# A change to a kernel

A Trainium2 kernel in raw Bass. Each change is traced through the code before it is run; then its result is given, and at the end why.

## The inputs

From the reference program:

~~~python
kernel_name = 'mk_xattn_ffn_d1_seqx_r2_95a615'
~~~

The reference program's inputs, by name, type and shape:

~~~text
x: float32 [1, 4096, 512]
ctx_1024: float32 [1, 3202, 512]
L0_xattn_Wq: float32 [512, 512]
L0_xattn_bq: float32 [512]
L0_xattn_Wk: float32 [512, 512]
L0_xattn_bk: float32 [512]
L0_xattn_Wv: float32 [512, 512]
L0_xattn_bv: float32 [512]
L0_xattn_Wo: float32 [512, 512]
L0_xattn_bo: float32 [512]
L0_ffn_W_enc: float32 [512, 1024]
L0_ffn_b_enc: float32 [1024]
L0_ffn_W_s2c: float32 [1024, 64]
L0_ffn_b_s2c: float32 [64]
L0_ffn_Wr: float32 [64, 8]
L0_ffn_br: float32 [8]
L0_ffn_W1: float32 [8, 64, 512]
L0_ffn_b1: float32 [8, 512]
L0_ffn_W2: float32 [8, 512, 64]
L0_ffn_b2: float32 [8, 64]
L0_ffn_W_c2s: float32 [64, 1024]
L0_ffn_b_c2s: float32 [1024]
L0_ffn_W_dec: float32 [1024, 512]
L0_ffn_b_dec: float32 [512]
L0_ffn_ln_g: float32 [512]
L0_ffn_ln_b: float32 [512]
~~~

## The kernel

This version passes the check below. Parts that the changes do not touch are left out, as marked.

~~~python
from contextlib import ExitStack
import concourse.bass as bass
from concourse import mybir
F32 = mybir.dt.float32
F32R = mybir.dt.float32r
BF16 = mybir.dt.bfloat16
ALU = mybir.AluOpType
ACT = mybir.ActivationFunctionType
AX_X = mybir.AxisListType.X
P = 128
BLK = 512
NQ = 4096
# ... lines 13 to 16 left out
H = 16
HD = 32
HG = P // HD
NG = H // HG
SCALE = HD ** -0.5
EPS = 1e-5
QB = NQ // BLK
# ... lines 24 to 28 left out
FC = FH // P
# ... lines 30 to 35 left out
def reach(eng, sem, n):
    if not isinstance(n, int) or n > 0:
        eng.wait_ge(sem, n)
# ... lines 39 to 42 left out
class Tools:
    def __init__(self, nc, ctx):
        self.nc, self.ctx = nc, ctx
    def sb(self, name, shape, dt=F32):
        return self.ctx.enter_context(self.nc.sbuf_tensor(name, shape, dt))
    def banks(self, n, name):
        return [self.ctx.enter_context(self.nc.psum_tensor(f"{name}{i}", [P, BLK], F32)) for i in range(n)]
    def sem(self, name):
        return self.ctx.enter_context(self.nc.semaphore(name))
def project_keys_values(nc, ctxT, wkT, wvT, bk, bv, kT_hi, kT_lo, v_dram, k_stored, v_stored, load_ahead):
    ctx = ExitStack()
    with ctx:
# ... lines 55 to 64 left out
        bank = t.banks(4, "kv_bank")
# ... lines 66 to 73 left out
        bank_free = t.sem("kv_bank_free")
        JOBS = 2 * DC
        PAIRS = (KB - 1) // 2
        assert KB == 2 * PAIRS + 1
        N_LAST = KT * P - (KB - 1) * BLK
        assert N_LAST == 2 * P
# ... lines 80 to 86 left out
        with nc.Block() as block:
            @block.sync
            def _(sp):
# ... lines 90 to 101 left out
            def _(pool):
                pool.dma_start(bk_col[:, :], bk).then_inc(bias_loaded, 16)
                pool.dma_start(bv_all[:, :], bv.partition_broadcast(P)).then_inc(bias_loaded, 16)
                def store(b, u, before, more):
                    n = BLK if more else N_LAST
                    cols = bass.ds(b * BLK, n)
                    pool.wait_ge(bank_free, 4 + JOBS * b + DC)
                    pool.dma_start(kT_hi[:, cols].rearrange("(c p) n -> p c n", p=P), as_f32(k_hi[:, u, :, 0:n])).then_inc(k_stored[u], 16)
                    pool.dma_start(kT_lo[:, cols].rearrange("(c p) n -> p c n", p=P), as_f32(k_lo[:, u, :, 0:n])).then_inc(k_stored[u], 16)
                    pool.wait_ge(bank_free, 4 + JOBS * b + DC + n // P)
# ... lines 112 to 114 left out
            def _(act):
                for w, hi in enumerate((wk_hi, wv_hi)):
# ... lines 117 to 122 left out
                def body(b, u, before, more):
                    for n in range(DC):
# ... lines 125 to 129 left out
                        act.activation(k_hi[:, u, n, 0:w], bank[n][:, 0:w], ACT.Identity, bias=bk_col[:, n:n + 1]).then_inc(k_hi_ready, 1)
# ... lines 131 to 136 left out
            def _(dve):
                dve.sem_inc(bank_free, 4)
                for w, (hi, lo) in enumerate(((wk_hi, wk_lo), (wv_hi, wv_lo))):
# ... lines 140 to 145 left out
                def body(b, u, before, more):
                    dve.wait_ge(bias_loaded, 32)
                    for n in range(DC):
                        dve.wait_ge(k_hi_ready, DC * b + n + 1)
                        w = BLK if more else N_LAST
                        dve.scalar_tensor_tensor(k_lo[:, u, n, 0:w], bank[n][:, 0:w], bk_col[:, n:n + 1], as_f32(k_hi[:, u, n, 0:w]),
                                                 ALU.add, ALU.subtract).then_inc(bank_free, 1)
                    for n in range(DC if more else N_LAST // P):
# ... lines 154 to 156 left out
                        dve.tensor_tensor(v_out[:, u, n], bank[n][:, :], bv_all[:, :], ALU.add).then_inc(bank_free, 1)
# ... lines 158 to 163 left out
            def _(pe):
                pe.wait_ge(w_lo_ready, 1)
                def body(b, u, before, more):
                    pe.wait_ge(c_lo_ready, DC * (b + 1))
                    w = BLK if more else N_LAST
                    for n in range(JOBS if more else DC + N_LAST // P):
                        pe.wait_ge(bank_free, JOBS * b + n + 1)
                        if n == DC:
                            pe.wait_ge(w_lo_ready, 2)
                        first = True
                        for c in range(DC):
# ... lines 175 to 182 left out
                            for k, (lhsT, rhs) in enumerate(terms):
                                out = bank[n % DC][:, 0:w] if n < DC else bank[n % DC][:, :]
                                mm = pe.matmul(out, lhsT, rhs, start=first, stop=(c == DC - 1 and k == 2))
                                first = False
                        mm.then_inc(job_done, 1)
                blocks(pe, body)
def project_queries(nc, x, bq, ident, neg_half, eps, qT_hi, qT_lo, w_in, x_first, first_loaded, q_stored, fill_rows, spread_rows, load_first):
    ctx = ExitStack()
    with ctx:
# ... lines 192 to 203 left out
        bank = t.banks(4, "q_bank")
# ... lines 205 to 226 left out
        with nc.Block() as block:
            @block.sync
            def _(sp):
# ... lines 230 to 236 left out
                def first(b, u, before):
                    spread_rows(sp)
                blocks(sp, first, process)
            @block.gpsimd
            def _(pool):
# ... lines 242 to 256 left out
            def _(act):
# ... lines 258 to 264 left out
                def process(b, u, before, prepare_next):
                    for n in range(DC):
# ... lines 267 to 272 left out
                        act.activation(q_hi[:, u, n], bank[n][:, :], ACT.Identity, bias=bq_col[:, n:n + 1]).then_inc(q_hi_ready, 1)
                blocks(act, prepare, process)
            @block.vector
            def _(dve):
# ... lines 277 to 291 left out
                def q_low(b, u, n):
                    dve.wait_ge(q_hi_ready, DC * b + n + 1)
                    dve.scalar_tensor_tensor(q_lo[:, u, n], bank[n][:, :], bq_col[:, n:n + 1], as_f32(q_hi[:, u, n]),
                                             ALU.add, ALU.subtract).then_inc(q_lo_ready, 1)
                def first(b, u, before):
# ... lines 297 to 316 left out
                blocks(dve, first, process)
            @block.tensor
            def _(pe):
# ... lines 320 to 326 left out
                def process(b, u, before, prepare_next):
                    for n in range(DC):
# ... lines 329 to 334 left out
                        for c in range(DC):
                            cols = slice(n * P, (n + 1) * P)
                            for k, (w, xx) in enumerate(((wq_hi, xT_hi), (wq_hi, xT_lo), (wq_lo, xT_hi))):
                                mm = pe.matmul(bank[n][:, :], w[:, c, cols], xx[:, u, c],
# ... lines 339 to 341 left out
R_HI, R_MID, R_LO, R_MAX = 0, HD, 2 * HD, 3 * HD
R_END = R_MAX + 2 * HG
SLOTS = 6
QBUFS = 4
K_RING = 8
CHAINS = 2
S_RING, M_BANKS = 3, 4
def key_tiles(j):
    return min(4 * j + 4, KT)
def key_chunks(j):
    return min(j + 1, KB)
STEPS = [(j, kt) for j in range(QB) for kt in range(key_tiles(j))]
ST = len(STEPS)
FIRST_STEP = [STEPS.index((j, 0)) for j in range(QB)] + [ST]
ALL_STEPS = [(g, s, j, kt) for g in range(NG) for s, (j, kt) in enumerate(STEPS)]
assert all(key_tiles(j) % 2 == 0 for j in range(QB))
# ... lines 358 to 365 left out
def adder(j, kt):
    if kt > 4 * j or kt == KT - 1:
        return "matmul"
    return "transfer" if j and kt % 5 in (2, 4) and kt <= key_tiles(j) - 4 else "pool"
def pool_adds(j, kt):
    return adder(j, kt) == "pool" and (kt != 0 or j == 0)
def chain(j, kt):
    return sum(adder(j, k) == "transfer" for k in range(kt)) % CHAINS
def moves(j, kt, c):
    return adder(j, kt) == "transfer" and chain(j, kt) == c
def starts_chain(j, kt):
    return sum(adder(j, k) == "transfer" for k in range(kt)) < CHAINS
PO = sum(pool_adds(j, kt) for j, kt in STEPS)
PO_BEFORE = [sum(pool_adds(j, kt) for j, kt in STEPS[:s]) for s in range(ST + 1)]
# ... lines 380 to 386 stand in the diff
        for r in range(4):
            seen = min((4 * j + r + 1) * P, NK)
            for h in range(HG):
                n = min(BLK, seen - c * BLK)
                first_masked = (4 * j + r) * P - c * BLK
                masked = min(P, n - first_masked) if first_masked < n else 0
                units.append((r, h, c, n, first_masked, masked))
    return units
UNITS = [max_units(j) for j in range(QB)]
# ... lines 396 to 416 stand in the diff
def released(at, g, j, c):
    free = []
    if j >= QBUFS:
        free.append(ST * g + FIRST_STEP[j - QBUFS + 1])
    elif g > 0:
        free.append(ST * (g - 1) + FIRST_STEP[j + QBUFS + 1])
    if g > 0 and c > 0:
        free.append(ST * (g - 1) + FIRST_STEP[QB - 1] + min(4 * c, KT))
    elif g > 1:
        free.append(ST * (g - 1))
    return at[max(free) + 3][0] if free else 0
def wanted():
    at = work_axis()
    jobs = []
    for g in range(NG):
        for j in range(QB):
            for i, unit in enumerate(UNITS[j]):
                if (g or j) and i == ROWS_BEHIND:
                    before = (g, j - 1) if j else (g - 1, QB - 1)
                    start = ST * before[0] + FIRST_STEP[before[1]]
                    jobs.append((("rows", *before), 0, at[max(0, start - ROWS_EARLY)][0]))
                jobs.append((("unit", g, j, i), released(at, g, j, unit[2]), at[-1][-1]))
    last = at[ST * (NG - 1) + FIRST_STEP[QB - 1] - ROWS_EARLY][0]
    jobs[-1] = (jobs[-1][0], jobs[-1][1], last - 8)
    jobs.append((("rows", NG - 1, QB - 1), last - 1, last))
    lead = len(UNITS[0]) + ROWS_BEHIND + 1 + ROWS_BEHIND
    when, now = [], 0
    for n, (_, release, _) in enumerate(jobs[lead:], lead):
# ... lines 445 to 503 stand in the diff
    for row, src in ((R_HI, kT_hi), (R_MID, kT_hi), (R_LO, kT_lo)):
        sp.dma_start(as_f32(k_sb[row:row + HD, :, at:at + n]),
                     src[bass.ds(g * P, P), c * BLK:c * BLK + n].rearrange("(h d) n -> d h n", d=HD)
                     ).then_inc(k_loaded[at // BLK], 16)
def load_values(sp, v_dram, v_sb, v_loaded, g, c):
    n = min(BLK, KT * P - c * BLK)
    sp.dma_start(v_sb[:, 4 * c:4 * c + n // P, :],
                 v_dram[c * BLK:c * BLK + n, bass.ds(g * P, P)].rearrange("(t p) n -> p t n", p=P)
                 ).then_inc(v_loaded[c], 16)
def attend(nc, qT_hi, qT_lo, kT_hi, kT_lo, v_dram, aT, ident_b, mask, maskT, load_weights, k_sb, v_sb, k_loaded, v_loaded,
           rows_spread, q_stored):
    ctx = ExitStack()
    with ctx:
        t = Tools(nc, ctx)
        q_sb = [t.sb(f"q_sb{i}", [P, HG, BLK], F32R) for i in range(QBUFS)]
        pT = t.sb("pT", [P, SLOTS, HG, BLK])
        ones = t.sb("ones", [P, HD])
        part_sum, moved_sum = t.sb("part_sum", [P, 2, HG, BLK]), t.sb("moved_sum", [P, CHAINS, HG, BLK])
        row_max = t.sb("row_max", [P, 2, 4, HG, KB])
        max_terms = t.sb("max_terms", [P, 4, HG, 2])
# ... lines 524 to 526 left out
        s_bank = t.banks(S_RING, "s_bank")
        m_bank = t.banks(M_BANKS, "m_bank")
# ... lines 529 to 536 left out
        s_done = t.sem("s_done")
        exp_done = t.sem("exp_done")
        p_used = t.sem("p_used")
        pool_added, moved = t.sem("pool_added"), [t.sem(f"moved_sum_added{c}") for c in range(CHAINS)]
# ... lines 541 to 543 left out
        TILES = HG * ST
        def slot(S):
            return S % SLOTS
        def units_through(g, j, i):
            return NU * g + UNITS_BEFORE[j] + i + 1
        with nc.Block() as block:
            @block.sync
            def _(sp):
# ... lines 552 to 560 left out
                def spread_rows(g, j):
                    hold(sp, row_copied, QB * g + j + 1, passed)
                    rows = q_sb[j % QBUFS][R_MAX:R_END]
                    sp.dma_start(as_f32(rows[:, 1:HG]),
                                 as_f32(rows[:, 0:1]).to_broadcast([R_END - R_MAX, HG - 1, BLK])).then_inc(max_rows[j % QBUFS], 16)
# ... lines 566 to 570 left out
                for p in FIRST_JOBS:
                    if BANK_JOBS[p][0] == "rows":
                        spread_rows(*BANK_JOBS[p][1:])
                for S, (g, s, j, kt) in enumerate(ALL_STEPS):
                    if kt == 0 and S:
                        hold(sp, s_done, HG * S, passed)
                        if j == 0:
                            load_q(g, QBUFS - 1)
                            if g < NG - 1:
                                load_k(g + 1, 0)
                            hold(sp, p_used, S, passed)
                            load_v(g, KB - 1)
                        elif j + QBUFS - 1 < QB:
                            if g == 0:
                                hold(sp, q_stored[(j + QBUFS - 1) % 2], 32 * ((j + QBUFS - 1) // 2 + 1), passed)
                            load_q(g, j + QBUFS - 1)
                        elif g < NG - 1:
                            load_q(g + 1, j + QBUFS - 1 - QB)
                    if j == QB - 1 and kt in range(4, KT, 4) and g < NG - 1:
                        hold(sp, s_done, HG * S, passed)
                        load_k(g + 1, kt // 4)
# ... lines 592 to 598 stand in the diff
            def _(pool):
                pool.memset(ones[:, :], 1.0).then_inc(const_ready, 1)
                pool.memset(neg_parts[:, :, :], 0.0).then_inc(const_ready, 1)
                pool.memset(max_terms[:, :, :, :], 0.0).then_inc(const_ready, 1)
                def move(S, g, s, j, kt):
                    c = chain(j, kt)
                    reach(pool, exp_done, HG * (S + 1))
                    if starts_chain(j, kt):
                        reach(pool, block_done, QB * g + (j if j > 1 else 0))
                        pool.dma_start(moved_sum[:, c], pT[:, slot(S)]).then_inc(moved[c], 16)
                    else:
                        reach(pool, moved[c], 16 * (TR[c] * g + TR_BEFORE[c][s]))
                        pool.dma_start(moved_sum[:, c], pT[:, slot(S)], accum_op=ALU.add).then_inc(moved[c], 16)
                def add(S, g, s, j, kt):
                    if kt == (1 if j else 0):
                        reach(pool, block_done, QB * g + j - 1)
                    reach(pool, exp_done, HG * (S + 1))
                    reach(pool, pool_added, PO * g + PO_BEFORE[s])
                    q0 = first_query(j, kt)
                    total = part_sum[:, j % 2, :, q0:]
                    if kt == 0:
                        pool.tensor_copy(total, pT[:, slot(S), :, q0:]).then_inc(pool_added, 1)
                    else:
                        pool.tensor_tensor(total, pT[:, slot(S - 1), :, q0:] if j and kt == 1 else total,
                                           pT[:, slot(S), :, q0:], ALU.add).then_inc(pool_added, 1)
# ... lines 624 to 627 left out
                for S, (g, s, j, kt) in enumerate(ALL_STEPS):
                    if adder(j, kt) == "transfer":
# ... lines 630 to 632 left out
                    if S - NORMALISE in SUMS_AT:
                        normalise(*SUMS_AT[S - NORMALISE])
                normalise(NG - 1, QB - 1)
            @block.scalar
            def _(act):
                def copy_block(g, j):
                    reach(act, p_used, ST * g + FIRST_STEP[j + 1])
                    reach(act, a_stored[j % 2], 16 * (QB // 2 * g + j // 2))
                    act.activation(o_sb[:, j % 2], o_bank[:, :], ACT.Copy).then_inc(o_copied, 1)
# ... lines 642 to 644 left out
                def max_to_rows(p, g, j):
                    reach(act, maxT_done, QB * g + j + 1)
                    q_rows = q_sb[j % QBUFS][R_MAX:R_END]
                    act.activation(q_rows[:, 0], m_bank[p % M_BANKS][R_MAX:R_END, :], ACT.Copy).then_inc(row_copied, 1)
                def rows_among(places):
                    for p in places:
                        if BANK_JOBS[p][0] == "rows":
                            max_to_rows(p, *BANK_JOBS[p][1:])
                def reuse_slot(n):
                    if n < 0:
                        return
                    g, s, j, kt = ALL_STEPS[n]
                    reach(act, p_used, n + 1)
                    if adder(j, kt) == "transfer":
                        c = chain(j, kt)
                        reach(act, moved[c], 16 * (TR[c] * g + TR_BEFORE[c][s + 1]))
                    elif adder(j, kt) == "pool":
                        reach(act, pool_added, PO * g + PO_BEFORE[s + 1 + (kt == 0)])
                    else:
                        reach(act, block_done, QB * g + j + 1)
                rows_among(FIRST_JOBS)
# ... lines 666 to 681 stand in the diff
                    act.wait_ge(a_stored[i], 16 * NG * QB // 2)
            @block.vector
            def _(dve):
                dve.wait_ge(const_ready, 3)
                def take_max(p, g, j, i):
                    r, h, c, n, _, _ = UNITS[j][i]
                    reach(dve, unit_done, units_through(g, j, i))
                    dve.tensor_reduce(row_max[:, j % 2, r, h, c:c + 1], m_bank[p % M_BANKS][:, 0:n], AX_X, ALU.max
                                      ).then_inc(unit_max, 1)
                    if i == len(UNITS[j]) - 1:
                        negate(g, j)
                def negate(g, j):
                    n = QB * g + j
                    blocks = row_max[:, j % 2, :, :, 0:key_chunks(j)]
                    reach(dve, unit_max, units_through(g, j, len(UNITS[j]) - 1))
# ... lines 697 to 703 left out
                    with nc.allow_low_precision(reason="the second part of a split into two bf16 parts"):
                        dve.tensor_reduce(neg_parts[:, :, R_MAX + 1:R_END:2], max_terms[:, :, :, :], AX_X, ALU.add, negate=True
                                          ).then_inc(neg_ready, 1)
                def take_denominators(p, g, j):
                    reach(dve, block_done, QB * g + j + 1)
                    reach(dve, a_ready, QB * g + j)
                    dve.transpose(den[:, :], m_bank[p % M_BANKS][:, :]).then_inc(den_taken, 1)
# ... lines 711 to 713 left out
                    dve.reciprocal(rden_col[:, :], den[:, 0:BLK:HD]).then_inc(rden_col_ready, 1)
                def spread(g, j):
                    reach(dve, rden_col_ready, QB * g + j + 1)
                    dve.transpose(den[:, :], rden_col[:, :].unsqueeze(2).to_broadcast([P, BLK // HD, HD])).then_inc(rden_ready, 1)
                def consume(places):
                    for p in places:
                        if BANK_JOBS[p][0] == "unit":
                            take_max(p, *BANK_JOBS[p][1:])
                        elif BANK_JOBS[p][0] == "denominators":
                            take_denominators(p, *BANK_JOBS[p][1:])
# ... lines 724 to 730 stand in the diff
                        spread(*SUMS_AT[S - SPREAD])
                consume([len(BANK_JOBS) - 1])
                invert(NG - 1, QB - 1)
                spread(NG - 1, QB - 1)
            @block.tensor
            def _(pe):
                pe.wait_ge(const_ready, 3)
                pe.wait_ge(rows_spread, 16 * HG)
                def bank_free(p):
                    if p < M_BANKS:
                        return
                    kind, g, j, *i = BANK_JOBS[p - M_BANKS]
                    if kind == "unit":
                        reach(pe, unit_max, units_through(g, j, *i))
                    elif kind == "rows":
                        reach(pe, row_copied, QB * g + j + 1)
                    else:
                        reach(pe, den_taken, QB * g + j + 1)
                def job(p):
                    kind, *which = BANK_JOBS[p]
                    if kind == "unit":
                        unit(p, *which)
                    elif kind == "rows":
                        transpose_max(p, *which)
                    else:
                        denominators(p, *which)
                def unit(p, g, j, i):
                    r, h, c, n, first_masked, masked = UNITS[j][i]
                    if i == 0:
                        reach(pe, q_loaded[j % QBUFS], 48 * (QB // QBUFS * g + j // QBUFS + 1))
                    if c == j and r == 0 and h == 0:
                        reach(pe, k_loaded[key_slot(g, c) // BLK], 48 * ((KB * g + c) // K_RING + 1))
                    bank_free(p)
                    at = key_slot(g, c)
                    out = m_bank[p % M_BANKS]
                    mm = pe.matmul(out[:, 0:n], q_sb[j % QBUFS][0:R_MAX, h, r * P:(r + 1) * P], k_sb[0:R_MAX, h, at:at + n],
                                   start=True, stop=not masked)
                    if masked:
                        mm = pe.matmul(out[:, first_masked:n], ident_b[:, :], mask[:, 0:masked], start=False, stop=True)
                    mm.then_inc(unit_done, 1)
                def transpose_max(p, g, j):
                    reach(pe, neg_ready, 2 * (QB * g + j + 1))
                    bank_free(p)
                    for r in range(4):
                        mm = pe.matmul(m_bank[p % M_BANKS][0:R_END, r * P:(r + 1) * P], neg_parts[:, r], ident_b[:, :],
                                       start=True, stop=True)
                    mm.then_inc(maxT_done, 1)
                def denominators(p, g, j):
                    reach(pe, pool_added, PO * g + PO_BEFORE[FIRST_STEP[j + 1]])
                    for c in range(CHAINS) if j else ():
                        reach(pe, moved[c], 16 * (TR[c] * g + TR_BEFORE[c][FIRST_STEP[j + 1]]))
                    bank_free(p)
                    out = [m_bank[p % M_BANKS][h * HD:(h + 1) * HD, :] for h in range(HG)]
                    end = key_tiles(j) - 1
                    for h in range(HG):
                        pe.matmul(out[h], ones[:, :], part_sum[:, j % 2, h], start=True, stop=False)
                    for c in range(CHAINS) if j else ():
                        for h in range(HG):
                            pe.matmul(out[h], ones[:, :], moved_sum[:, c, h], start=False, stop=False)
                    for kt in range(end + 1):
                        if adder(j, kt) == "matmul":
                            q0, rows = first_query(j, kt), key_rows(kt)
                            for h in range(HG):
                                mm = pe.matmul(out[h][:, q0:], ones[0:rows, :], pT[0:rows, slot(ST * g + FIRST_STEP[j] + kt), h, q0:],
                                               start=False, stop=kt == end)
                    mm.then_inc(block_done, 1)
                def scores(S, h):
                    g, s, j, kt = ALL_STEPS[S]
                    q0 = first_query(j, kt)
                    if h == 0 and kt == 0:
                        reach(pe, max_rows[j % QBUFS], 16 * (QB // QBUFS * g + j // QBUFS + 1))
                    n = HG * S + h
                    reach(pe, exp_done, max(0, n - S_RING + 1))
                    out = s_bank[n % S_RING]
                    at = key_column(g, kt)
                    mm = pe.matmul(out[:, q0:], k_sb[0:R_END, h, at:at + P], q_sb[j % QBUFS][0:R_END, h, q0:],
                                   start=True, stop=kt < 4 * j)
                    if kt >= 4 * j:
                        mm = pe.matmul(out[:, q0:q0 + P], ident_b[:, :], maskT[:, :], start=False, stop=True)
                    mm.then_inc(s_done, 1)
                def weigh_values(S):
                    g, s, j, kt = ALL_STEPS[S]
                    q0, rows = first_query(j, kt), key_rows(kt)
                    reach(pe, exp_done, HG * (S + 1))
                    if kt % 4 == 0 and kt // 4 == j:
                        reach(pe, v_loaded[j], 16 * (g + 1))
                    if kt == 0:
                        reach(pe, o_copied, QB * g + j)
                    for h in range(HG):
                        mm = pe.matmul(o_bank[h * HD:(h + 1) * HD, q0:], v_sb[0:rows, kt, h * HD:(h + 1) * HD],
                                       pT[0:rows, slot(S), h, q0:], start=kt == 0, stop=kt == key_tiles(j) - 1)
                    mm.then_inc(p_used, 1)
# ... lines 823 to 838 stand in the diff
    with ctx:
        t = Tools(nc, ctx)
        bo_all = t.sb("bo_all", [P, D])
        a_in = t.sb("a_in", [P, 2, DC, BLK])
        a_hi, a_lo = t.sb("a_hi", [P, 2, DC, BLK], F32R), t.sb("a_lo", [P, 2, DC, BLK], F32R)
        x_in = t.sb("o_x_in", [P, 2, 4, D])
        x1 = t.sb("x1", [P, 4, D])
        xn = t.sb("o_xn", [P, 2, 4, D])
        stats = t.sb("o_stats", [P, 2, 4, 6])
# ... lines 848 to 851 left out
        bank, tbank = t.banks(4, "o_job_bank"), t.banks(4, "o_tbank")
# ... lines 853 to 883 left out
        assert len(later_weights) == len(PIECE_AFTER)
        def nothing(b, u, before):
            pass
        with nc.Block() as block:
            @block.sync
            def _(sp):
                def load_piece(n):
                    hold(sp, w_lo_ready, n + 1, passed)
                    stage, src, _, _ = later_weights[n]
                    sp.dma_start(stage, src).then_inc(piece_loaded, 16)
                sp.dma_start(bo_all[:, :], bo.partition_broadcast(P)).then_inc(bias_loaded, 16)
                def store(b, u, before):
                    rows = bass.ds(b * BLK, BLK)
                    hold(sp, x1_ready, 4 * (b + 1), passed)
                    sp.dma_start(x1_dram[rows, :].rearrange("(t p) n -> p t n", p=P), x1[:, :, :]).then_inc(x1_stored, 16)
# ... lines 899 to 919 left out
            def _(act):
# ... lines 921 to 927 left out
                def copy_t(b, u, before):
# ... lines 929 to 932 left out
                    if isinstance(b, int) and b in PIECE_AFTER:
                        n = PIECE_AFTER.index(b)
                        act.wait_ge(piece_loaded, 16 * (n + 1))
                        stage, _, hi, _ = later_weights[n]
# ... lines 937 to 939 left out
            def _(pool):
# ... lines 941 to 955 left out
            def _(dve):
                dve.wait_ge(w_hi_ready, 1)
                dve.tensor_tensor(wo[:, DC:2 * DC, :], raw[:, :, :], as_f32(wo[:, 0:DC, :]), ALU.subtract).then_inc(w_lo_ready, 1)
                def residual(b, u, before):
                    reach(dve, xn_ready, 4 * b)
                    reach(dve, x1_stored, 16 * b)
                    for k in range(4):
                        dve.wait_ge(job_done, 4 * b + k + 1)
                        dve.wait_ge(xb_ready, 4 * b + k + 1)
                        dve.tensor_tensor(x1[:, k], bank[k][:, :], x_in[:, u, k], ALU.add).then_inc(x1_ready, 1)
# ... lines 966 to 980 left out
                def behind(b, u, before):
# ... lines 982 to 986 left out
                    if isinstance(b, int) and b in PIECE_AFTER:
                        n = PIECE_AFTER.index(b)
                        stage, _, hi, lo = later_weights[n]
# ... lines 990 to 993 left out
            def _(pe):
                pe.wait_ge(w_lo_ready, 1)
                def project(b, u, before):
                    for n in range(4):
# ... lines 998 to 1000 left out
                        rows = slice(n * P, (n + 1) * P)
                        for c in range(DC):
                            for k, (a, w) in enumerate(((a_hi, c), (a_hi, DC + c), (a_lo, c))):
                                mm = pe.matmul(bank[n][:, :], a[:, u, c, rows], wo[:, w], start=(c == 0 and k == 0),
# ... lines 1005 to 1017 left out
RING = 4
AHEAD = 5
assert JOBS % RING == 0
def ring_jobs(last):
    jobs = [("enc", m) for m in range(AHEAD, FC)] + [("next", 0)]
    for k in range(E * EC):
        if k == GATE_AT:
            jobs += [("next", 1), ("next", 2)] + [("gate", p) for p in range(PAIR)]
        jobs.append(("w1", k))
    jobs += [("next", 3), ("c2s", 0), ("c2s", 1), ("next", 4)] + [("c2s", m) for m in range(2, FC)]
    return [job for job in jobs if not (last and job[0] == "next")]
RING_JOBS = {last: ring_jobs(last) for last in (False, True)}
PLACE = {last: {job: AHEAD + n for n, job in enumerate(jobs)} for last, jobs in RING_JOBS.items()}
assert len(RING_JOBS[False]) == JOBS
def feed_forward(nc, xT_hi, xT_lo, x1_dram, w, we_hi, we_lo, wd_hi, wd_lo, w1_parts, hT, ident, neg_half, eps, out):
    ctx = ExitStack()
    with ctx:
# ... lines 1035 to 1062 left out
        ring, acc = t.banks(RING, "ring"), t.banks(4, "acc")
# ... lines 1064 to 1092 left out
        with nc.Block() as block:
            @block.sync
            def _(sp):
# ... lines 1096 to 1100 left out
                def load(b, u, before, last):
                    if not last:
# ... lines 1103 to 1117 left out
            def _(pool):
                pool.memset(sel_f[:, :, :, :], 0.0).then_inc(built, 1)
                for n, row in enumerate((0, HD)):
# ... lines 1121 to 1127 left out
                def body(b, u, before, last):
# ... lines 1129 to 1142 left out
            def _(act):
# ... lines 1144 to 1149 left out
                for n, stage in enumerate((y, hT)):
# ... lines 1151 to 1153 left out
                def body(b, u, before, last):
# ... lines 1155 to 1157 left out
                    for n, (kind, k) in enumerate(RING_JOBS[last]):
                        act.wait_ge(ring_done, JOBS * b + AHEAD + n + 1)
                        src = ring[(AHEAD + n) % RING]
                        if kind == "enc":
# ... lines 1162 to 1166 left out
                        elif kind == "next":
                            spikes_in(b + 1, k, src)
                        elif kind == "gate":
# ... lines 1170 to 1172 left out
                        elif kind == "w1":
# ... lines 1174 to 1181 left out
                for m in range(AHEAD):
                    act.wait_ge(ring_done, m + 1)
                    act.activation(sT[:, m], ring[m % RING][:, :], ACT.Sigmoid, bias=be_col[:, m:m + 1]).then_inc(ring_free, 1)
                for n, stage in enumerate((y, hT)):
# ... lines 1186 to 1190 left out
            def _(dve):
# ... lines 1192 to 1196 left out
                for n, stage in enumerate((y, hT)):
# ... lines 1198 to 1201 left out
                def body(b, u, before, last):
# ... lines 1203 to 1237 left out
                    assert steps[0] == ROUTE
# ... lines 1239 to 1244 left out
                    for p in range(PAIR):
                        dve.wait_ge(h_used, 2 + EC * (PAIR * b + p + 1))
                        dve.wait_ge(ring_free, RING + JOBS * b + PLACE[last]["gate", p] + 1)
# ... lines 1248 to 1254 left out
                    for m in range(FC):
                        dve.wait_ge(ring_free, RING + JOBS * b + PLACE[last]["c2s", m] + 1)
# ... lines 1257 to 1288 left out
            def _(pe):
# ... lines 1290 to 1292 left out
                def encode(dst, m, u):
                    cols = slice(m * P, (m + 1) * P)
                    for c in range(DC):
                        for k, (ww, xx) in enumerate(((we_hi, x_hi), (we_hi, x_lo), (we_lo, x_hi))):
# ... lines 1297 to 1299 left out
                def body(b, u, before, last):
                    def bank(job):
                        n = PLACE[last][job]
                        pe.wait_ge(ring_free, JOBS * b + n + 1)
                        return ring[n % RING]
                    def to_cont(m):
# ... lines 1306 to 1309 left out
                        else:
                            place = PLACE[last]["enc", m]
# ... lines 1312 to 1314 left out
                    def encode_next(m):
                        if not last:
                            if m == 0:
                                pe.wait_ge(x_loaded[1 - u], 32 * (before + u + 1))
                            encode(bank(("next", m)), m, 1 - u)
                    for m in range(AHEAD, FC):
                        encode(bank(("enc", m)), m, u)
# ... lines 1322 to 1327 left out
                    def hidden(k):
                        p, c, half = k // (2 * EC), k % (2 * EC) // 2, k % 2
                        dst = bank(("w1", k))
# ... lines 1331 to 1337 left out
                    def expert_out(q):
                        p, c = q // EC, q % EC
                        pe.wait_ge(ring_free, RING + JOBS * b + PLACE[last]["w1", 2 * q + 1] + 1)
# ... lines 1341 to 1351 left out
                    def spread_gates():
# ... lines 1353 to 1358 left out
                        for p in range(PAIR):
                            dst = bank(("gate", p))
# ... lines 1361 to 1372 left out
                    def spikes(m):
                        dst = bank(("c2s", m))
# ... lines 1375 to 1377 left out
                    def decode(m):
                        pe.wait_ge(sp_lo_ready, 2 + FC * b + m + 1)
                        for k in range(4):
                            rows = slice(k * P, (k + 1) * P)
                            for n, (a, ww) in enumerate(((sp_hi, wd_hi), (sp_hi, wd_lo), (sp_lo, wd_hi))):
                                mm = pe.matmul(acc[k][:, :], a[:, m % 2, rows], ww[:, m], start=(m == 0 and n == 0),
# ... lines 1384 to 1400 left out
def decoder_layer(nc, a):
    ctx = ExitStack()
    with ctx:
# ... lines 1404 to 1417 left out
        with nc.Block() as block:
            @block.gpsimd
            def _(pool):
# ... lines 1421 to 1433 left out
                pool.affine_select(out=head_rows[:, :], in_=head_rows[:, :], compare_op=ALU.is_ge, fill=0.0, base=-R_MAX,
                                   pattern=[[-2, HG]], channel_multiplier=1).then_inc(built, 1)
                pool.wait_ge(built, 12)
                pool.affine_select(out=head_rows[:, :], in_=head_rows[:, :], compare_op=ALU.is_ge, fill=0.0, base=R_MAX + 1,
                                   pattern=[[2, HG]], channel_multiplier=-1).then_inc(built, 1)
# ... lines 1439 to 1447 left out
        with attention:
# ... lines 1449 to 1455 left out
            k_sb = attention.enter_context(nc.sbuf_tensor("k_sb", [P, HG, K_RING * BLK], F32R))
# ... lines 1457 to 1459 left out
            def spread_rows(sp):
                hold(sp, rows_filled, 1, passed)
                for h in range(HG):
                    rows = as_f32(k_sb[R_MAX:R_END, h]).rearrange("p (c n) -> p c n", n=BLK)
                    sp.dma_start(rows[:, 1:K_RING], rows[:, 0:1].to_broadcast([R_END - R_MAX, K_RING - 1, BLK])).then_inc(rows_spread, 16)
# ... lines 1465 to 1516 left out
~~~

## The check

Each version is built for the chip and then run in the instruction-level simulator with its race detector on. The run must end, and the outputs must be finite and agree with the reference within bounds. A version can fail by a data race, a semaphore race, a deadlock, NaN or inf, wrong values, a read of memory that it has not written, or a refusal by the build. The simulator fills memory that was never written with NaN and refuses most reads of bytes that still belong to an earlier tile.

## Change 1, to the kernel above

~~~diff
--- before.py
+++ after.py
@@ -380,7 +380,7 @@
 TR_BEFORE = [[sum(moves(j, kt, c) for j, kt in STEPS[:s]) for s in range(ST + 1)] for c in range(CHAINS)]
 TR = [TR_BEFORE[c][ST] for c in range(CHAINS)]
 DEN_AFTER, INVERT, SPREAD, NORMALISE, STORE = 2, 1, 2, 3, 7
-SUMS_AT = {ST * g + FIRST_STEP[j + 1] + DEN_AFTER: (g, j) for g in range(NG) for j in range(QB) if (g, j) != (NG - 1, QB - 1)}
+SUMS_BEHIND = {ST * g + FIRST_STEP[j + 1] + DEN_AFTER: (g, j) for g in range(NG) for j in range(QB) if (g, j) != (NG - 1, QB - 1)}
 def max_units(j):
     units = []
     for c in range(key_chunks(j)):
@@ -396,21 +396,24 @@
 NU = sum(map(len, UNITS))
 UNITS_BEFORE = [sum(map(len, UNITS[:j])) for j in range(QB + 1)]
 ROWS_BEHIND, ROWS_EARLY = 8, 3
-ORDER = ((0, 1, 2, "values", 3), (0, 1, 2, 3))
-T_MATMUL, T_MASK, T_VALUES, T_TURN, T_LOAD = 0.235, 0.07, 0.82, 0.1, 0.1
-T_TO_READ, T_TO_WRITE = 0.5, 0.06
+T_MATMUL, T_MASK, T_VALUES, T_TURN = 0.235, 0.06, 0.82, 0.1
+T_TO_VALUES, T_FROM_VALUES, T_SECOND = 0.17, 0.13, 0.1
+T_TO_READ, T_TO_WRITE = 0.28, 0.05
 T_EXP, T_EXP_END, T_MAX, T_MAX_END = 0.48, 0.6, 0.6, 0.68
-T_AHEAD, T_BEHIND = 2.0, 4.0
+T_NEGATE, T_ROWS, T_ROWS_COPY = 2.6, 0.3, 0.52
+T_AHEAD, T_BEHIND = 6.0, 2.0
+T_EXP_LEFT, T_VALUES_LEFT, T_MAX_LEFT = 0.8, 1.4, 0.6
 def widths(j, kt):
     return (BLK - first_query(j, kt)) / BLK
 def work_axis():
     t, at = 0, []
     for S, (g, s, j, kt) in enumerate(ALL_STEPS):
         at.append([])
-        for item in ORDER[S % 2]:
-            at[-1].append(t)
+        for item in ((0, 1, 2, 3, "values") if S % 2 else range(HG)):
+            if item != "values":
+                at[-1].append(t)
             if item == "values":
-                t += 2 * T_VALUES * widths(j, kt) + 2 * T_TURN + (4.5 * T_VALUES if S in SUMS_AT else 0)
+                t += 2 * T_VALUES * widths(j, kt) + 2 * T_TURN + (4.5 * T_VALUES if S + 1 in SUMS_BEHIND else 0)
             else:
                 t += T_MATMUL * widths(j, kt) + (T_MASK if kt >= 4 * j else 0)
     return at
@@ -445,59 +448,140 @@
         now = max(now + max(0, min((due - now) / (m - n + 1) for m, (_, _, due) in enumerate(jobs[n:], n))), release)
         when.append(now)
     return at, [job for job, _, _ in jobs], lead, when
+class Model:
+    def __init__(self, lead):
+        self.pe = self.act = self.dve = 0
+        self.exp_end, self.bank_end, self.last, self.behind_values = [], [0] * lead, None, 2
+    def turn(self):
+        if self.last == "values":
+            self.behind_values = 0
+            self.pe += T_FROM_VALUES
+        else:
+            self.behind_values += 1
+            self.pe += T_SECOND if self.behind_values == 1 else 0
+        self.last = "scores"
+    def bank_free(self):
+        return max(self.pe, self.bank_end[-M_BANKS] + T_TO_WRITE)
+    def score_free(self):
+        return max(self.pe, self.exp_end[-S_RING] + T_TO_WRITE if len(self.exp_end) >= S_RING else 0)
+    def values_free(self, v):
+        first, second = (self.exp_end[HG * S + HG - 1] + T_TO_WRITE for S in (2 * v, 2 * v + 1))
+        return max(self.pe, first, second - T_VALUES)
+    def score(self, j, kt):
+        self.pe = self.score_free()
+        self.turn()
+        self.pe += T_MATMUL * widths(j, kt) + (T_MASK if kt >= 4 * j else 0)
+        self.act = max(self.act, self.pe + T_TO_READ)
+        self.exp_end.append(self.act + T_EXP_END - T_EXP + (T_EXP - 0.06) * widths(j, kt))
+        self.act += 0.06 + (T_EXP - 0.06) * widths(j, kt)
+    def unit(self, n, masked, last):
+        self.pe = self.bank_free()
+        self.turn()
+        self.pe += T_MATMUL * n / BLK + (T_MASK if masked else 0)
+        self.dve = max(self.dve, self.pe + T_TO_READ)
+        self.bank_end.append(self.dve + T_MAX_END - T_MAX + 0.07 + (T_MAX - 0.07) * n / BLK)
+        self.dve += 0.07 + (T_MAX - 0.07) * n / BLK + (T_NEGATE if last else 0)
+    def rows(self):
+        self.pe = self.bank_free()
+        self.turn()
+        self.pe += T_ROWS
+        self.act = max(self.act, self.pe + T_TO_READ) + T_ROWS_COPY
+        self.bank_end.append(self.act + T_EXP_END - T_EXP)
+    def values(self, v):
+        self.pe = self.values_free(v)
+        self.pe += 0 if self.last == "values" else T_TO_VALUES
+        for S in (2 * v, 2 * v + 1):
+            _, _, j, kt = ALL_STEPS[S]
+            self.pe = max(self.pe, self.exp_end[HG * S + HG - 1] + T_TO_WRITE) + T_VALUES * widths(j, kt)
+        self.last = "values"
+    def denominators(self, j):
+        own = sum(widths(j, kt) for kt in range(key_tiles(j)) if adder(j, kt) == "matmul")
+        self.pe = self.bank_free() + T_VALUES * (1 + (CHAINS if j else 0) + own) + T_TURN
+        self.dve = max(self.dve, self.pe + T_TO_READ) + T_MAX
+        self.bank_end.append(self.dve + T_MAX_END - T_MAX)
 def schedule():
     at, jobs, lead, when = wanted()
-    ring, places, left = jobs[:lead], [], []
+    ring, left = jobs[:lead], []
+    places = [[[] for _ in range(HG)] for _ in ALL_STEPS]
     latest = len(ALL_STEPS)
     for job, t in zip(reversed(jobs[lead:]), reversed(when)):
         if job[0] == "rows":
             latest = ST * job[1] + FIRST_STEP[job[2]] - ROWS_EARLY
         left.insert(0, (job, t, latest))
-    pe = act = dve = 0
-    exp_end, bank_end = [0] * S_RING, [0] * lead
-    def do(job):
-        nonlocal pe, act, dve
-        kind, g, j, *i = job
-        pe = max(pe, bank_end[-M_BANKS] + T_TO_WRITE + T_LOAD)
-        if kind == "unit":
-            _, _, _, n, _, masked = UNITS[j][i[0]]
-            pe += T_MATMUL * n / BLK + (T_MASK if masked else 0)
-            dve = max(dve, pe - T_MATMUL + T_TO_READ)
-            bank_end.append(dve + T_MAX_END * n / BLK)
-            dve += T_MAX * n / BLK + (1 if i[0] == len(UNITS[j]) - 1 else 0)
-        elif kind == "rows":
-            pe += 2 * T_MATMUL
-            act = max(act, pe + T_TO_READ) + 2 * T_EXP
-            bank_end.append(act)
+    model = Model(lead)
+    n = v = 0
+    here = None
+    sums_at, sums = {}, 0
+    def slot_free(S):
+        if S < SLOTS:
+            return True
+        g, _, j, kt = ALL_STEPS[S - SLOTS]
+        return S - SLOTS < 2 * v and (adder(j, kt) != "matmul" or QB * g + j < sums)
+    while n < HG * len(ALL_STEPS) or 2 * v < len(ALL_STEPS) or left:
+        S, h = divmod(min(n, HG * len(ALL_STEPS) - 1), HG)
+        early = left[0][1] - at[S][h] if left else 0
+        must = bool(left) and S >= left[0][2]
+        ready = {}
+        if left and (must or early <= T_AHEAD):
+            ready["unit"] = model.bank_free()
+        if not must and n < HG * len(ALL_STEPS) and slot_free(S):
+            ready["score"] = model.score_free()
+        if not must and 2 * v < len(ALL_STEPS) and n >= 2 * HG * (v + 1):
+            ready["values"] = model.values_free(v)
+        first = min(ready.values()) + 0.03
+        ready = [kind for kind in ready if ready[kind] <= first]
+        due = "unit" in ready and early <= 0
+        if must or due and early < -T_BEHIND:
+            kind = "unit"
+        elif "score" in ready and model.act - model.pe < T_EXP_LEFT:
+            kind = "score"
+        elif due and model.dve - model.pe < T_MAX_LEFT:
+            kind = "unit"
+        elif "values" in ready and model.act - model.pe >= T_VALUES_LEFT:
+            kind = "values"
+        elif due:
+            kind = "unit"
         else:
-            pe += (4.5 if j else 2.5) * T_VALUES
-            dve = max(dve, pe + T_TO_READ) + T_MAX_END
-            bank_end.append(dve)
-        ring.append(job)
-    for S, (_, _, j, kt) in enumerate(ALL_STEPS):
-        places.append([])
-        for k, item in enumerate(ORDER[S % 2]):
-            first = len(ring)
-            if item == "values":
-                pe += 2 * T_TURN + 2 * T_VALUES * widths(j, kt)
-                if S in SUMS_AT:
-                    do(("denominators", *SUMS_AT[S]))
+            kind = "score" if "score" in ready else "values" if "values" in ready else "unit"
+        if kind == "score":
+            here = places[S][h]
+            model.score(*ALL_STEPS[S][2:])
+            n += 1
+        elif kind == "unit":
+            job = left.pop(0)[0]
+            if job[0] == "rows":
+                model.rows()
             else:
-                pe = max(pe, exp_end[-S_RING] + T_TO_WRITE + T_LOAD) + T_MATMUL * widths(j, kt) + (T_MASK if kt >= 4 * j else 0)
-                act = max(act, pe - T_MATMUL + T_TO_READ)
-                exp_end.append(act + T_EXP_END * widths(j, kt))
-                act += T_EXP * widths(j, kt)
-            while left and (len(ring) - first < 2 or S >= left[0][2]):
-                early = left[0][1] - at[S][k]
-                late = S >= left[0][2] or early < -T_BEHIND
-                if early > T_AHEAD or not late and bank_end[-M_BANKS] + T_TO_WRITE + T_LOAD > pe:
-                    break
-                do(left.pop(0)[0])
-            places[-1].append(range(first, len(ring)))
-    assert not left
+                _, _, _, width, _, masked = UNITS[job[2]][job[3]]
+                model.unit(width, masked, job[3] == len(UNITS[job[2]]) - 1)
+            here.append(("bank", len(ring)))
+            ring.append(job)
+        else:
+            model.values(v)
+            here.append(("values", v))
+            v += 1
+            if 2 * v in SUMS_BEHIND:
+                g, j = SUMS_BEHIND[2 * v]
+                model.denominators(j)
+                here.append(("bank", len(ring)))
+                ring.append(("denominators", g, j))
+                sums += 1
+                sums_at[(n - 1) // HG] = (g, j)
     ring.append(("denominators", NG - 1, QB - 1))
-    return ring, range(lead), places
-BANK_JOBS, FIRST_JOBS, PLACES = schedule()
+    return ring, range(lead), places, sums_at
+BANK_JOBS, FIRST_JOBS, PLACES, SUMS_AT = schedule()
+def bank_places(places):
+    return [p for what, p in places if what == "bank"]
+def copies_at():
+    at = {}
+    for S, places in enumerate(PLACES):
+        for h, here in enumerate(places):
+            for what, v in here:
+                if what == "values" and 2 * v + 2 < len(ALL_STEPS) and ALL_STEPS[2 * v + 2][3] == 0:
+                    g, _, j, _ = ALL_STEPS[2 * v + 1]
+                    at[HG * S + h + 2] = (g, j)
+    return at
+COPIES_AT = copies_at()
 def load_keys(sp, kT_hi, kT_lo, k_sb, k_loaded, g, c):
     n = min(BLK, KT * P - c * BLK)
     at = key_slot(g, c)
@@ -592,7 +676,7 @@
                         hold(sp, p_used, S, passed)
                         load_v(g + 1, kt // 4 - 1)
                     for places in PLACES[S]:
-                        for p in places:
+                        for p in bank_places(places):
                             if BANK_JOBS[p][0] == "rows":
                                 spread_rows(*BANK_JOBS[p][1:])
             @block.gpsimd
@@ -666,16 +750,15 @@
                 for S, (g, s, j, kt) in enumerate(ALL_STEPS):
                     q0, rows = first_query(j, kt), key_rows(kt)
                     reuse_slot(S - SLOTS)
-                    for item, places in zip(ORDER[S % 2], PLACES[S]):
-                        if item in range(HG):
-                            reach(act, s_done, HG * S + item + 1)
-                            act.activation(pT[0:rows, slot(S), item, q0:], s_bank[(HG * S + item) % S_RING][0:rows, q0:],
-                                           ACT.Exp, scale=SCALE).then_inc(exp_done, 1)
-                        rows_among(places)
+                    for h, places in enumerate(PLACES[S]):
+                        reach(act, s_done, HG * S + h + 1)
+                        act.activation(pT[0:rows, slot(S), h, q0:], s_bank[(HG * S + h) % S_RING][0:rows, q0:],
+                                       ACT.Exp, scale=SCALE).then_inc(exp_done, 1)
+                        rows_among(bank_places(places))
+                        if HG * S + h in COPIES_AT:
+                            copy_block(*COPIES_AT[HG * S + h])
                     if S - STORE in SUMS_AT:
                         store_block(*SUMS_AT[S - STORE])
-                    if kt == 0 and S:
-                        copy_block(*((g, j - 1) if j else (g - 1, QB - 1)))
                 copy_block(NG - 1, QB - 1)
                 store_block(NG - 1, QB - 1)
                 for i in range(2):
@@ -724,7 +807,7 @@
                 consume(FIRST_JOBS)
                 for S in range(len(ALL_STEPS)):
                     for places in PLACES[S]:
-                        consume(places)
+                        consume(bank_places(places))
                     if S - INVERT in SUMS_AT:
                         invert(*SUMS_AT[S - INVERT])
                     if S - SPREAD in SUMS_AT:
@@ -823,16 +906,14 @@
                 for p in FIRST_JOBS:
                     job(p)
                 for S in range(len(ALL_STEPS)):
-                    for item, places in zip(ORDER[S % 2], PLACES[S]):
-                        if item in range(HG):
-                            scores(S, item)
-                        elif S:
-                            weigh_values(S - 2)
-                            weigh_values(S - 1)
-                        for p in places:
-                            job(p)
-                weigh_values(len(ALL_STEPS) - 2)
-                weigh_values(len(ALL_STEPS) - 1)
+                    for h, places in enumerate(PLACES[S]):
+                        scores(S, h)
+                        for what, n in places:
+                            if what == "values":
+                                weigh_values(2 * n)
+                                weigh_values(2 * n + 1)
+                            else:
+                                job(n)
                 job(len(BANK_JOBS) - 1)
 def project_output(nc, x, aT, wo, wo_loaded, bo, ident, neg_half, eps, x1_dram, xT_hi, xT_lo, raw, later_weights):
     ctx = ExitStack()
~~~

### Trace

1. The diff, hunk by hunk.
- `SUMS_AT` becomes `SUMS_BEHIND`, a build-time table; `SUMS_AT` is later returned by `schedule()`.
- `ORDER` and the timing constants are replaced, `T_AHEAD` goes from 2.0 to 6.0, and `work_axis` charges values after the four scores of each odd step.
- `Model` and a new `schedule()` choose the PE order of scores, `m_bank` jobs and value pairs. `PLACES[S][h]` now holds `("bank", p)` or `("values", v)`. `COPIES_AT` is new.
- SP and DVE filter places through `bank_places`.
- ACT moves `copy_block` (`o_bank` to `o_sb`, `o_copied`) to `COPIES_AT`.
- PE issues `scores(S, h)`, then that place's list. No shape, buffer or semaphore count changes.

2. Does `schedule()` itself run? `here` is None until a score is taken. At the first trip `score_free` gives 0, while `bank_free` gives 0 + 0.05, beyond `first` = 0 + 0.03, so only the score is ready; `must` needs S >= FIRST_STEP[1] - 3 = 1. `here` is therefore set first. Can `ready` be empty? If a slot blocks S by `S - SLOTS < 2 * v`, then S >= 2v + 6 and values v are available. If it blocks by `sums`, the first such S is F + 3 in blocks 0 to 5 (slot of F - 3, kt = 4j+1) and F + 5 in blocks 6 and 7, where F is the next block's first step. The pair (F, F+1) is then already scored and can run, and it adds the denominators. Not empty.

3. Slot reuse on ACT: `reuse_slot(S - 6)` waits `p_used`, and for "matmul" steps `block_done` QB*g+j+1. First case: S = 7 reuses step 1 of block 0, needing `block_done` 1. Denominators (0, 0) are placed when 2v = 6 = FIRST_STEP[1] + 2, and `slot_free(7)` requires `sums` >= 1, so they precede score 7 on PE. For step S - 6 < 2v the values also precede. The pool and transfer waits depend on exps of earlier steps. No cycle from slots.

4. Score banks: PE waits `exp_done` n - 2, with the index n unchanged and scores in ascending order. `m_bank` jobs keep `bank_free(p)` on job p - 4, and p is `len(ring)` at the append, so numbering and PE order agree. DVE and ACT visit the same places in the same order.

5. The moved copy: values v that end a block, placed after score n, give key n + 2. ACT copies after exp n + 2 and waits `p_used` FIRST_STEP[j+1]. Score n + 2 follows values v on PE, so ACT's wait is met. The last block is excluded by `2 * v + 2 < len(ALL_STEPS)` and copied after the loop. Every block is copied once, in order.

6. The reverse wait: `weigh_values` with kt == 0 waits `o_copied` QB*g+j. If values v + 1 followed v with fewer than two scores between, PE would wait for a copy that ACT makes after a score PE has not issued. Does the model forbid it? No line does explicitly. Values v + 1 need n >= 8(v+2), so v would have to be placed seven or more scores after becoming available at 8(v+1).

7. Estimating that lag: a score adds 0.48 to `act` and 0.235 to `pe`, so consecutive scores raise act - pe by about 0.24. From about 0.5 to 0.8 after narrow diagonal scores, roughly three or four reach 1.4, where values win over a due unit; a full `S_RING` of 3 also removes "score" from `ready`. Due units can stretch this. After F - 1, however, the axis jumps only 2*0.82*0.25 + 0.2, about 0.6, in blocks 0 to 5, so one or two units come due there. The larger jump of 3.69 comes after F + 1, which delays v + 1, not v. Values v land about four scores late, leaving about four before v + 1. This is an estimate, not a guard.

8. A related cycle: at key n ACT runs `rows_among` before the copy, so PE placing values v + 1 and then a rows job after the same score n would cycle. That needs exactly two scores between v and v + 1; the same margin covers it.

9. Does `T_AHEAD` = 6.0 put units before their loads can be issued? `released` gives at[free + 3][0]. For q, free is a block start F; three steps cost 0.94 + (0.94 + 1.84 + 3.69) + 0.94 = 8.35, or about 7.95 when block 0 follows, both above 6. The unit stays after step F's scores begin, and SP's `hold(sp, s_done, HG * S, passed)` is met.

10. For keys, free = FIRST_STEP[7] + 4c, with no denominators: 0.94 + 2.78 + 0.94 = 4.66, so a unit may come 1.34 before at[free]. The last score of step free - 1 sits at at[free] - 2.07, so the earliest place is after that score is issued. `load_k`'s own hold is for scores through free - 1, though for a later chunk SP must first pass the `hold(sp, p_used, S, passed)` of the chunk before. It likely closes, narrowly.

11. `must` ignores `early`. The tightest q case, the first eight units of (g, 3), has latest ST*g + 9 against a load at ST*g. That closes.

12. `SUMS_AT` key D is (n-1)//4, with n >= 4(F+2), so D is at least F+1; the slot test on `sums` keeps it to F+2 at most in blocks 0 to 5 and F+4 in blocks 6 and 7. Consecutive short blocks: take D = ST+2, then at least ST+5. DVE's `reach(dve, a_ready, ...)` at ST+5 needs the Pool's normalise after step ST+5, whose exps are already scored; spread ran at ST+4. That closes for a D of at most ST+2.

13. `o_sb` reuse: block (g+1, 1) is copied near ST+13 and needs the store of block 7, issued at D+7 <= ST+11. In group 0, block 2's copy near 24 needs block 0's store near 13. Both are in order. The body of normalise is left out, but its waits do not change.

14. Races: `o_bank` overwrite is guarded by `o_copied`, the copy by `p_used`, `pT` by `reuse_slot`, `part_sum` and `moved_sum` by `block_done`. Operands and engines are as before.

15. Weighing: no certain fault was found. The riskiest new ordering is the copy two exps after a block's last values, against `reach(pe, o_copied, QB * g + j)`; `n >= 2 * HG * (v + 1)` spaces the pairs enough by the estimate. The forecast is a pass, with a deadlock as the remaining risk.

Verdict before the run: it passes the check (chance of passing: 77 in 100).

### Result

The version deadlocked.

~~~text
DeadlockException: Deadlock detected!
simulate(): machine quiescent with 49 timeline(s) still parked — deadlock:
  core 0 I-14960: parked on SemWait { wait: SyncWait { sync_type: semaphore, id: 182, ant_name: Some("o_copied"), wait_mode: sem_ge_imm, wait_value: Some(1), wait_reg: None }, receive_overhead_ns: 29 }
  core 0 I-2189: parked on SemWait { wait: SyncWait { sync_type: semaphore, id: 170, ant_name: Some("max_row_copied"), wait_mode: sem_ge_imm, wait_value: Some(3), wait_reg: None }, receive_overhead_ns: 0 }
  core 0 I-2597: parked on SemWait { wait: SyncWait { sync_type: semaphore, id: 176, ant_name: Some("exp_done"), wait_mode: sem_ge_imm, wait_value: Some(32), wait_reg: None }, receive_overhead_ns: 8 }
  core 0 I-4086: parked on SemWait { wait: SyncWait { sync_type: semaphore, id: 181, ant_name: Some("block_done"), wait_mode: sem_ge_imm, wait_value: Some(1), wait_reg: None }, receive_overhead_ns: 4 }
[cut]
~~~

## Trying a fix

Step 6 found this cycle. `o_copied` 1 is what values of step 4 need. `block_done` 1 matches `reuse_slot(1)` before exp 28, while block 0's copy key is 28 or later. A repair must copy before the next pair in the tensor engine's order; delaying the pair would starve `slot_free(7)`.

~~~diff
--- before.py
+++ after.py
@@ -747,4 +747,8 @@
                     else:
                         reach(act, block_done, QB * g + j + 1)
+                copies = sorted(COPIES_AT.items())
+                def copy_through(at):
+                    while copies and copies[0][0] <= at:
+                        copy_block(*copies.pop(0)[1])
                 rows_among(FIRST_JOBS)
                 for S, (g, s, j, kt) in enumerate(ALL_STEPS):
@@ -755,7 +759,10 @@
                         act.activation(pT[0:rows, slot(S), h, q0:], s_bank[(HG * S + h) % S_RING][0:rows, q0:],
                                        ACT.Exp, scale=SCALE).then_inc(exp_done, 1)
-                        rows_among(bank_places(places))
-                        if HG * S + h in COPIES_AT:
-                            copy_block(*COPIES_AT[HG * S + h])
+                        copy_through(HG * S + h)
+                        for what, n in places:
+                            if what == "bank":
+                                rows_among([n])
+                            elif n and ALL_STEPS[2 * n][3] == 0:
+                                copy_through(HG * S + h + 2)
                     if S - STORE in SUMS_AT:
                         store_block(*SUMS_AT[S - STORE])
~~~

A copy still comes two exps later where it can, but never after the place of the next block's first values, and rows jobs keep their order in `PLACES` around those values. Its `p_used` count then always comes from earlier tensor engine work, so steps 6 and 8 both close, across slot waits too. Copies stay one per block and in order. The remaining risk is a second fault in the new schedule, such as the narrow load margins of step 10, which the early deadlock hid. Chance of passing: 77 in 100.

The patched version passed the check.

The pass confirms that tying the copy to the next block's first pair ends the deadlock, in the simulator only, as the patched version was not run on a chip. It does not prove the two calls of `copy_through` separately. The cause takes `block_done` 1 as ACT's; `reach(dve, block_done, QB * g + j + 1)` fits too. `schedule()` still models no copy, and an early copy holds later exps behind `p_used`.

## Why change 1 failed

Rule: in-order engines that wait on each other need one common order of their work. Here, whatever ACT puts in front of a copy must not need the values pair that waits for that copy.

`at[HG * S + h + 2] = (g, j)` fixes the copy's place by the pair before it and ignores where the next pair lands. Before the change, ACT copied after all four exps of a block's first step, and PE weighed that step only after scores of a later step, so the copy always came first. By the code, a chip would hang too: these are unmet semaphore waits in program order.

The trace in hindsight. Step 6 named the right cycle, and step 7 dismissed it by an estimate. It assumed that scores raise `act - pe` to 1.4. With `S_RING` 3, full-width scores alone give about 0.76, 1.005 and 1.25; after that the fourth score's bank holds the lead to about 1.1. So `model.act - model.pe >= T_VALUES_LEFT` is not met by scores alone. The first `due` branch comes before values even where it is met, and the second wherever it is not. `must` also shuts values out. Values can still be taken when neither a score nor a due unit is ready, but that rests on modelled times. The slot tests are the only limit on the lag that does not.

Step 2 found that step 7 of the schedule blocks on `sums` and said that the pair "can run". That holds in `schedule()`, which has no copy in it, but not on PE. Step 3's "No cycle from slots" left out the copy, and step 5 took score n + 2 for granted. Step 8 rested on the same margin, and step 15 took `n >= 2 * HG * (v + 1)` for a spacing, though it sets only the earliest place of each pair.

Joining steps 2, 3 and 5 gives the condition for the failing version: pair 1 must follow score 25 or an earlier one, so that its copy does not stand behind exp 28. No printed line ensured that. The patched version no longer needs it, because ACT makes any copy still due when it meets the next block's first pair in `PLACES`.

To carry over. When a generated schedule replaces a fixed instruction order, check that its readiness tests, or the order in which the other engines walk it, cover every cross-engine wait the instructions make, here the `o_copied` wait together with the `block_done` slot wait. A timing estimate is no substitute for such a test.
